# A change to a kernel

A Trainium2 kernel in Tile for eight cores. Each change is traced through the code before it is run; then its result is given, and at the end why.

## The reference

~~~python
import numpy as np
import jax
import jax.numpy as jnp
def _softmax(x, axis=-1):
    return jax.nn.softmax(x, axis=axis)
def _gelu(x):
    return jax.nn.gelu(x, approximate=True)
def _silu(x):
    return jax.nn.silu(x)
def _sigmoid(x):
    return jax.nn.sigmoid(x)
def _layernorm(x, axis=-1, eps=1e-05):
    m = jnp.mean(x, axis=axis, keepdims=True)
    v = jnp.var(x, axis=axis, keepdims=True)
    return (x - m) / jnp.sqrt(v + eps)
def _scatter_add(tgt, idx, src, axis=0):
    return tgt.at[idx].add(src)
def _segment_sum(src, seg, n):
    return jax.ops.segment_sum(src, seg, n)
kernel_name = 'mk_adaln_d1_jaxref_r4_f8030c'
def setup_float32(seed: int=0):
    np.random.seed(seed)
    _w = jnp.asarray
    def _L0_attn_setup():
        import jax, jax.numpy as jnp
        import numpy as np
        BATCH, SEQ, D_MODEL, D_STATE = (4, 1024, 512, 256)
        key = jax.random.key(0)
        kx, kb, kc = jax.random.split(key, 3)
        x = jax.random.normal(kx, (BATCH, SEQ, D_MODEL), dtype=jnp.float32)
        B = jax.random.normal(kb, (D_STATE, D_MODEL), dtype=jnp.float32) * 0.01
        C = jax.random.normal(kc, (D_MODEL, D_STATE), dtype=jnp.float32) * 0.01
        D = jnp.zeros((D_MODEL,), dtype=jnp.float32)
        return {'x': x, 'B': B, 'C': C, 'D': D}
    _L0_attn_in = _L0_attn_setup()
    def _L0_ffn_setup():
        import jax, jax.numpy as jnp
        import numpy as np
        E = 8
        K = 2
        DIM = 512
        INTER = 352
        N_SHARED = 2
        STD = 0.02
        key = jax.random.key(0)
        ks = jax.random.split(key, 9)
        B, S = (2, 512)
        return {'x': jax.random.normal(ks[0], (B, S, DIM), dtype=jnp.float32), 'gate_w': jax.random.normal(ks[1], (E, DIM), dtype=jnp.float32) * STD, 'router_bias': jnp.zeros((E,), dtype=jnp.float32), 'W1': jax.random.normal(ks[2], (E, DIM, INTER), dtype=jnp.float32) * STD, 'W3': jax.random.normal(ks[3], (E, DIM, INTER), dtype=jnp.float32) * STD, 'W2': jax.random.normal(ks[4], (E, INTER, DIM), dtype=jnp.float32) * STD, 'sw1': jax.random.normal(ks[5], (N_SHARED * INTER, DIM), dtype=jnp.float32) * STD, 'sw3': jax.random.normal(ks[6], (N_SHARED * INTER, DIM), dtype=jnp.float32) * STD, 'sw2': jax.random.normal(ks[7], (DIM, N_SHARED * INTER), dtype=jnp.float32) * STD}
    _L0_ffn_in = _L0_ffn_setup()
    _L0_c = _w((lambda *s: np.random.randn(*s).astype(np.float32) * 0.05)(1, 512))
    _L0_wmod = _w((lambda *s: np.random.randn(*s).astype(np.float32) * 0.05)(512, 6 * 512) * 512 ** (-0.5))
    _d = {'L0_attn_x': _L0_attn_in['x'], 'L0_attn_B': _L0_attn_in['B'], 'L0_attn_C': _L0_attn_in['C'], 'L0_attn_D': _L0_attn_in['D'], 'L0_ffn_gate_w': _L0_ffn_in['gate_w'], 'L0_ffn_router_bias': _L0_ffn_in['router_bias'], 'L0_ffn_W1': _L0_ffn_in['W1'], 'L0_ffn_W3': _L0_ffn_in['W3'], 'L0_ffn_W2': _L0_ffn_in['W2'], 'L0_ffn_sw1': _L0_ffn_in['sw1'], 'L0_ffn_sw3': _L0_ffn_in['sw3'], 'L0_ffn_sw2': _L0_ffn_in['sw2'], 'L0_c': _L0_c, 'L0_wmod': _L0_wmod}
    _x0 = _d['L0_attn_x']
    _d['L0_attn_x'] = jax.random.normal(jax.random.fold_in(jax.random.key(0), 1), (1, 2048, 512), dtype=_x0.dtype)
    del _x0
    return _d
def reference_float32(L0_attn_x, L0_attn_B, L0_attn_C, L0_attn_D, L0_ffn_gate_w, L0_ffn_router_bias, L0_ffn_W1, L0_ffn_W3, L0_ffn_W2, L0_ffn_sw1, L0_ffn_sw3, L0_ffn_sw2, L0_c, L0_wmod):
    def _L0_attn_ref(x, B, C, D):
        import jax, jax.numpy as jnp
        import numpy as np
        BATCH, SEQ, D_MODEL, D_STATE = (4, 1024, 512, 256)
        state = jnp.tanh(jnp.einsum('bsd,nd->bsn', x, B))
        return jnp.einsum('bsn,dn->bsd', state, C) + D * x
    def _L0_ffn_ref(x, gate_w, router_bias, W1, W3, W2, sw1, sw3, sw2):
        import jax, jax.numpy as jnp
        import numpy as np
        E = 8
        K = 2
        DIM = 512
        INTER = 352
        N_SHARED = 2
        STD = 0.02
        B, S, D = x.shape
        X = x.reshape(-1, D)
        T = X.shape[0]
        logits = jnp.einsum('td,ed->te', X, gate_w)
        scores = jax.nn.sigmoid(logits)
        sel = scores + router_bias[None, :]
        _, idx = jax.lax.top_k(sel, K)
        w = jnp.take_along_axis(scores, idx, axis=1)
        w = w / jnp.clip(jnp.sum(w, axis=-1, keepdims=True), 1e-12)
        gate_full = jnp.zeros((T, E), dtype=w.dtype).at[jnp.arange(T)[:, None], idx].set(w)
        h1 = jnp.einsum('td,edh->eth', X, W1)
        h3 = jnp.einsum('td,edh->eth', X, W3)
        y = jnp.einsum('eth,ehd->etd', jax.nn.silu(h1) * h3, W2)
        out = jnp.einsum('etd,te->td', y, gate_full)
        shared = jnp.einsum('th,dh->td', jax.nn.silu(jnp.einsum('td,hd->th', X, sw1)) * jnp.einsum('td,hd->th', X, sw3), sw2)
        out = out + shared
        return out.reshape(B, S, D)
    x = L0_attn_x
    mod = (_silu(L0_c) @ L0_wmod).reshape(L0_c.shape[0], 6, 1, -1)
    sa, ca, ga, sb, cb, gb = (mod[:, 0], mod[:, 1], mod[:, 2], mod[:, 3], mod[:, 4], mod[:, 5])
    ga = (2 * (ga >= 0) - 1) * jnp.maximum(jnp.abs(ga), 0.25)
    gb = (2 * (gb >= 0) - 1) * jnp.maximum(jnp.abs(gb), 0.25)
    h = _layernorm(x, axis=-1) * (1 + ca) + sa
    x = x + ga * _L0_attn_ref(h, L0_attn_B, L0_attn_C, L0_attn_D)
    h = _layernorm(x, axis=-1) * (1 + cb) + sb
    x = x + gb * _L0_ffn_ref(h, L0_ffn_gate_w, L0_ffn_router_bias, L0_ffn_W1, L0_ffn_W3, L0_ffn_W2, L0_ffn_sw1, L0_ffn_sw3, L0_ffn_sw2)
    return x
_drawn_inputs = setup_float32
def setup_float32(seed=0):
    import zlib
    import numpy as np
    out = dict(_drawn_inputs(seed))
    spreads = {'L0_attn_D': (0.0, 0.325), 'L0_ffn_router_bias': (0.0, 0.8)}
    factors = {'L0_attn_B': 6.532,
     'L0_attn_C': 6.521,
     'L0_ffn_gate_w': 8.0,
     'L0_ffn_W1': 7.96,
     'L0_ffn_W3': 7.806,
     'L0_ffn_W2': 7.794,
     'L0_ffn_sw1': 3.999,
     'L0_ffn_sw3': 3.911,
     'L0_ffn_sw2': 3.904}
    for name, (base, spread) in spreads.items():
        noise = np.random.default_rng([zlib.crc32(name.encode()), seed]).standard_normal(out[name].shape)
        drawn = base * np.exp(spread * noise) if base else spread * noise
        out[name] = jnp.asarray(drawn.astype(out[name].dtype))
    for name, factor in factors.items():
        out[name] = (out[name] * factor).astype(out[name].dtype)
    return out
def setup_inputs():
    return {k: jnp.asarray(v).astype(jnp.bfloat16) for k, v in setup_float32(0).items()}
def reference(**inputs):
    out = reference_float32(**{k: v.astype(jnp.float32) for k, v in inputs.items()})
    return jax.tree.map(lambda v: v.astype(jnp.bfloat16), out)
~~~

## The kernel

This version passes the check below.

~~~python
from concourse import mybir
import concourse.bass as bass
from concourse.libnrt import PhysicalAddress, get_dma_mask_from_physical, logical_to_physical_core_id
BF = mybir.dt.bfloat16
F32 = mybir.dt.float32
I32 = mybir.dt.int32
ACT = mybir.ActivationFunctionType
ALU = mybir.AluOpType
PE = mybir.EngineType.PE
ENGINES = {PE, mybir.EngineType.Activation, mybir.EngineType.DVE, mybir.EngineType.SP}
G8 = [list(range(8))]
T = 256
D = 512
E = 8
HID = 352
SH = 704
MO = (0, 128, 224)
def input_shard_spec():
    every = ("core_a", "core_b", "hbm")
    return {"L0_attn_x": (None, every, None), "L0_wmod": (None, every)}
def kernel(tc, ins, outs):
    nc = tc.nc
    v, s, g, pe = nc.vector, nc.scalar, nc.gpsimd, nc.tensor
    out = outs[0]
    with (
        tc.sbuf_pool(name="keep", bufs=1) as K,
        tc.sbuf_pool(name="work", bufs=3) as W,
        tc.psum_pool(name="ps", bufs=1) as PS,
        tc.manual_schedule(engines=ENGINES),
    ):
        banks = [PS.tile([128, 512], F32, name=f"bank{i}") for i in range(8)]
        def f2(i):
            return banks[i][:].rearrange("p (i f) -> p i f", i=2)
        def b4(i):
            return banks[i][:].bitcast(BF).rearrange("p (c f) -> p c f", c=4)
        c_sb = K.tile([128, 4], BF, name="c_sb")
        wm = K.tile([128, 4, 384], BF, name="wm")
        x_sb = K.tile([128, 2, D], BF, name="x_sb")
        b_sb = K.tile([128, 2, D], BF, name="b_sb")
        cc_sb = K.tile([128, 4, 256], BF, name="cc_sb")
        d_row = K.tile([4, 128], BF, name="d_row")
        gw_sb = K.tile([8, D], BF, name="gw_sb")
        rb_bc = K.tile([128, E], BF, name="rb_bc")
        sw1 = K.tile([128, 6, D], BF, name="sw1")
        sw3 = K.tile([128, 6, D], BF, name="sw3")
        sw2 = K.tile([128, 4, SH], BF, name="sw2")
        w1 = [K.tile([128, 4, HID], BF, name=f"w1_{e}") for e in range(E)]
        w3 = [K.tile([128, 4, HID], BF, name=f"w3_{e}") for e in range(E)]
        w2 = [K.tile([128, 3, D], BF, name=f"w2_{e}") for e in range(E)]
        ident = K.tile([128, 128], BF, name="ident")
        ones = K.tile([128, 128], BF, name="ones")
        upper = K.tile([128, 128], BF, name="upper")
        iota_r = K.tile([128, 256], BF, name="iota_r")
        iota_c = K.tile([128, 2], F32, name="iota_c")
        mhalf = K.tile([128, 2], F32, name="mhalf")
        warm = K.tile([128, 2], F32, name="warm")
        s.dma_start(out=c_sb[:], in_=ins["L0_c"][0].rearrange("(p k) -> p k", k=4))
        nc.sync.dma_start(out=wm[:], in_=ins["L0_wmod"][:, :].rearrange("(p k) n -> p k n", k=4))
        v.memset(warm[:], 0.0)
        s.activation(warm[:, 0:1], warm[:, 1:2], ACT.Sigmoid)
        nc.sync.dma_start(out=x_sb[:], in_=ins["L0_attn_x"][0].rearrange("(a p) d -> p a d", p=128))
        nc.sync.dma_start(out=b_sb[:], in_=ins["L0_attn_B"][:, :].rearrange("(a p) d -> p a d", p=128))
        nc.sync.dma_start(out=cc_sb[:], in_=ins["L0_attn_C"][:, :].rearrange("(a p) d -> p a d", p=128))
        s.dma_start(out=gw_sb[:], in_=ins["L0_ffn_gate_w"][:, :])
        s.dma_start(out=d_row[:], in_=ins["L0_attn_D"][:].rearrange("(c p) -> c p", p=128))
        s.dma_start(out=rb_bc[:], in_=ins["L0_ffn_router_bias"][:].unsqueeze(0).to_broadcast([128, E]))
        v.memset(ident[:], 0.0)
        g.affine_select(out=ident[:], in_=ident[:], compare_op=ALU.not_equal, fill=1.0, base=0, pattern=[[-1, 128]], channel_multiplier=1)
        v.memset(ones[:], 1.0)
        v.memset(mhalf[:], -0.5)
        g.affine_select(out=upper[:], in_=ones[:], compare_op=ALU.is_gt, fill=0.0, base=0, pattern=[[1, 128]], channel_multiplier=-1)
        g.iota(iota_r[:], pattern=[[1, 256]], base=1, channel_multiplier=0, allow_small_or_imprecise_dtypes=True)
        g.iota(iota_c[:], pattern=[[128, 2]], base=1, channel_multiplier=1, allow_small_or_imprecise_dtypes=True)
        v.memset(banks[0][:], 0.0)
        for e in range(E):
            v.memset(w2[e][0:32, 2, :], 0.0)
        def spin(n):
            for _ in range(n):
                pe.matmul(banks[7][:, 0:128], ones[:], ones[:], start=True, stop=True)
        sg = K.tile([128, 4], F32, name="sg")
        scf = K.tile([128, 4], F32, name="scf")
        sc = K.tile([128, 4, 2], BF, name="sc")
        s.activation(sg[:], c_sb[:], ACT.Sigmoid)
        v.tensor_tensor(scf[:], sg[:], c_sb[:], ALU.mult)
        v.tensor_copy(sc[:, :, 0], scf[:])
        v.tensor_tensor(sc[:, :, 1], scf[:], sc[:, :, 0], ALU.subtract)
        spin(24)
        mp = banks[0][:, 0:6].rearrange("p (q i) -> p q i", i=2)
        for q in range(3):
            for k in range(4):
                pe.matmul(mp[:, q, :], wm[:, k, q * 128:(q + 1) * 128], sc[:, k, :], start=(k == 0), stop=(k == 3))
        mine = K.tile([128, 3], F32, name="mine")
        mods = K.tile([128, 8, 3], F32, name="mods")
        v.tensor_reduce(mine[:], mp[:], mybir.AxisListType.X, ALU.add)
        with tc.collective(replica_groups=G8, shared_outs=[mods[:]], sems=1) as cc:
            (recv,) = cc.sems
            inc = cc.remote_dma_broadcast_einops(mods[:], mine[:], remote_sem=recv, repeat="R p f -> S p R f")
            cc.wait_inc(recv, inc, acquire=[mods[:]])
        st1 = K.tile([128, 2, 6], F32, name="st1")
        mv1 = K.tile([128, 2, 2], F32, name="mv1")
        rs1 = K.tile([128, 2], F32, name="rs1")
        nm1 = K.tile([128, 2], F32, name="nm1")
        xf = K.tile([128, 2, D], F32, name="xf")
        xhi = K.tile([128, 2, D], BF, name="xhi")
        xlo = K.tile([128, 2, D], BF, name="xlo")
        def rstd(js, mv, rs, nm):
            v.tensor_scalar(rs[:, js], mv[:, js, 1], 1e-5, None, ALU.add)
            g.tensor_tensor(rs[:, js], rs[:, js], mhalf[:, js], ALU.pow)
            v.scalar_tensor_tensor(nm[:, js], mv[:, js, 0], -1.0, rs[:, js], ALU.mult, ALU.mult)
        hold = v.bn_stats(st1[:, 0, :], x_sb[:, 0, :])
        v.bn_stats(st1[:, 1, :], x_sb[:, 1, :])
        for j in range(2):
            v.bn_aggr(mv1[:, j, :], st1[:, j, :])
        rstd(slice(0, 2), mv1, rs1, nm1)
        def after(dma, inst):
            tc.add_manual_dep(dma.ins, inst.ins.name, mybir.DependencyInfo(mybir.DependencyClass.Sync, mybir.DependencyReason.DATA), reason="the broadcast first")
        for t, n in ((sw1, "L0_ffn_sw1"), (sw3, "L0_ffn_sw3")):
            q = nc.sync.dma_start(out=t[:, 0:5, :], in_=ins[n][0:640, :].rearrange("(a p) d -> p a d", p=128))
            if t is sw1:
                after(q, hold)
            nc.sync.dma_start(out=t[0:64, 5, :], in_=ins[n][640:704, :])
        nc.sync.dma_start(out=sw2[:], in_=ins["L0_ffn_sw2"][:, :].rearrange("(a p) h -> p a h", p=128))
        for e in range(E):
            nc.sync.dma_start(out=w1[e][:], in_=ins["L0_ffn_W1"][e].rearrange("(c p) h -> p c h", p=128))
            nc.sync.dma_start(out=w3[e][:], in_=ins["L0_ffn_W3"][e].rearrange("(c p) h -> p c h", p=128))
        for e in range(E):
            nc.sync.dma_start(out=w2[e][:, 0:2, :], in_=ins["L0_ffn_W2"][e, 0:256, :].rearrange("(c p) d -> p c d", p=128))
            nc.sync.dma_start(out=w2[e][32:128, 2, :], in_=ins["L0_ffn_W2"][e, 256:352, :])
        def flip(i, src, js=(0, 1)):
            pt = b4(i)
            for j in js:
                for c in range(4):
                    pe.transpose(pt[:, c, j * 128:(j + 1) * 128], src[:, j, c * 128:(c + 1) * 128], ident[:])
            return pt
        bT = K.tile([128, 4, 256], BF, name="bT")
        spin(8)
        s.copy(bT[:], flip(1, b_sb))
        gwT = K.tile([128, 4, E], BF, name="gwT")
        d_f = K.tile([128, 4], F32, name="d_f")
        pt = banks[0][:, 16:64].bitcast(BF)
        for c in range(4):
            pe.transpose(pt[:, c * E:(c + 1) * E], gw_sb[:, c * 128:(c + 1) * 128], ident[0:8, 0:8])
        pe.transpose(pt[:, 32:36], d_row[:], ident[0:4, 0:4])
        v.tensor_copy(gwT[:], pt[:, 0:32].rearrange("p (c e) -> p c e", c=4))
        v.tensor_copy(d_f[:], pt[:, 32:36])
        cT = K.tile([128, 2, D], BF, name="cT")
        pt = banks[2][:].bitcast(BF).rearrange("p (n d) -> p n d", n=2)
        for n in range(2):
            for c in range(4):
                pe.transpose(pt[:, n, c * 128:(c + 1) * 128], cc_sb[:, c, n * 128:(n + 1) * 128], ident[:])
        for j in range(2):
            v.tensor_scalar(xhi[:, j, :], x_sb[:, j, :], mv1[:, j, 0:1], rs1[:, j:j + 1], ALU.subtract, ALU.mult)
            s.activation(xf[:, j, :], x_sb[:, j, :], ACT.Identity, bias=nm1[:, j:j + 1], scale=rs1[:, j:j + 1])
        v.tensor_copy(cT[:], pt)
        xhiT = K.tile([128, 4, T], BF, name="xhiT")
        xloT = K.tile([128, 4, T], BF, name="xloT")
        xcT = K.tile([128, 4, T], BF, name="xcT")
        v.tensor_copy(xhiT[:], flip(3, xhi))
        for j in range(2):
            v.tensor_tensor(xlo[:, j, :], xf[:, j, :], xhi[:, j, :], ALU.subtract)
        dD = K.tile([128, 4, 128], BF, name="dD")
        for c in range(4):
            v.tensor_scalar(dD[:, c, :], ident[:], d_f[:, c:c + 1], None, ALU.mult)
        parts = (xhiT, xcT, xloT)
        pr = f2(5)
        def pre(i):
            for n in range(2):
                for c in range(4):
                    pe.matmul(pr[:, n, :], bT[:, c, n * 128:(n + 1) * 128], parts[i][:, c, :], start=(i == 0 and c == 0 and n == 0), stop=(i == 2 and c == 3), skip_group_check=True)
        def skip(i):
            for j in range(2):
                for c in range(4):
                    pe.matmul(banks[6 + j][:, c * 128:(c + 1) * 128], parts[i][:, c, j * 128:(j + 1) * 128], dD[:, c, :], start=(i == 0 and c == 0), stop=False, skip_group_check=True)
        pre(0)
        m6 = mods[:].rearrange("p r f -> p (r f)").rearrange("p (j c) -> p j c", c=4)
        for c in range(4):
            if c < 3:
                v.tensor_scalar(xcT[:, c, :], xhiT[:, c, :], m6[:, 1, c:c + 1], m6[:, 0, c:c + 1], ALU.mult, ALU.add)
            else:
                s.activation(xcT[:, c, :], xhiT[:, c, :], ACT.Identity, bias=m6[:, 0, c:c + 1], scale=m6[:, 1, c:c + 1])
        s.copy(xloT[:], flip(4, xlo))
        skip(0)
        pre(1)
        pre(2)
        swT = [K.tile([128, 4, SH], BF, name=f"swT{i}") for i in range(2)]
        def turn13(i, c, bk, copy):
            pt = banks[bk][:].bitcast(BF)
            t = (sw1, sw3)[i]
            for a in range(6):
                hp = 128 if a < 5 else 64
                pe.transpose(pt[:, a * 128:a * 128 + hp], t[0:hp, a, c * 128:(c + 1) * 128], ident[0:hp, 0:hp])
            copy(swT[i][:, c, :], pt[:, 0:SH])
        sw2T = K.tile([128, 6, D], BF, name="sw2T")
        def turn2(a, bk, copy):
            pt = banks[bk][:].bitcast(BF).rearrange("p (i d) -> p i d", i=2)
            for i in range(2):
                hp = 128 if a + i < 5 else 64
                for c in range(4):
                    pe.transpose(pt[0:hp, i, c * 128:(c + 1) * 128], sw2[:, c, (a + i) * 128:(a + i) * 128 + hp], ident[:])
            if a < 4:
                copy(sw2T[:, a:a + 2, :], pt)
            else:
                copy(sw2T[:, 4, :], pt[:, 0, :])
                copy(sw2T[0:64, 5, :], pt[0:64, 1, :])
        skip(1)
        skip(2)
        sgn = K.tile([128, 2, 4], F32, name="sgn")
        gab = K.tile([128, 2, 4], F32, name="gab")
        gh = K.tile([128, 2, 2, 4], BF, name="gh")
        v.tensor_scalar(sgn[:], m6[:, 2::3, :], 0.0, 2.0, ALU.is_ge, ALU.mult)
        v.scalar_tensor_tensor(gab[:], m6[:, 2::3, :], -1.0, m6[:, 2::3, :], ALU.mult, ALU.max)
        v.tensor_scalar(gab[:], gab[:], 0.25, None, ALU.max)
        v.scalar_tensor_tensor(gab[:], sgn[:], -1.0, gab[:], ALU.add, ALU.mult)
        v.tensor_copy(gh[:, 0], gab[:])
        v.tensor_tensor(gh[:, 1], gab[:], gh[:, 0], ALU.subtract)
        g_bc = K.tile([128, 2, D], F32, name="g_bc")
        def spread(i, bk):
            for c in range(4):
                for h in range(2):
                    pe.matmul(banks[bk][:, c * 128:(c + 1) * 128], gh[:, h, i, c:c + 1].to_broadcast([128, 128]), ident[:], start=(h == 0), stop=(h == 1))
            s.copy(g_bc[:, i, :], banks[bk][:])
        stf = K.tile([128, 2, T], F32, name="stf")
        shi = K.tile([128, 2, T], BF, name="shi")
        slo = K.tile([128, 2, T], BF, name="slo")
        for n in range(2):
            s.activation(stf[:, n, :], pr[:, n, :], ACT.Tanh)
            v.tensor_copy(shi[:, n, :], stf[:, n, :])
            v.tensor_tensor(slo[:, n, :], stf[:, n, :], shi[:, n, :], ALU.subtract)
        spread(0, 1)
        turn13(0, 0, 2, s.copy)
        turn13(0, 1, 3, v.tensor_copy)
        one_c = K.tile([128, 4], F32, name="one_c")
        gmf = K.tile([128, 4, E], F32, name="gmf")
        gm = K.tile([128, 2, 4, E], BF, name="gm")
        sbp = K.tile([128, 2, 4], BF, name="sbp")
        x1 = K.tile([128, 2, D], F32, name="x1")
        st2 = K.tile([128, 2, 6], F32, name="st2")
        mv2 = K.tile([128, 2, 2], F32, name="mv2")
        rs2 = K.tile([128, 2], F32, name="rs2")
        nm2 = K.tile([128, 2], F32, name="nm2")
        for j in range(2):
            for n in range(2):
                for i, st in enumerate((shi, slo)):
                    pe.matmul(banks[6 + j][:], st[:, n, j * 128:(j + 1) * 128], cT[:, n, :], start=False, stop=(i == 1 and n == 1), skip_group_check=True)
        turn13(0, 2, 4, s.copy)
        turn13(0, 3, 5, s.copy)
        spread(1, 1)
        for c in range(4):
            turn13(1, c, 2 + c, s.copy if c < 3 else v.tensor_copy)
        for j in range(2):
            v.tensor_tensor(x1[:, j, :], banks[6 + j][:], g_bc[:, 0, :], ALU.mult)
            v.tensor_tensor(x1[:, j, :], x1[:, j, :], x_sb[:, j, :], ALU.add)
            v.bn_stats(st2[:, j, :], x1[:, j, :])
            v.bn_aggr(mv2[:, j, :], st2[:, j, :])
            rstd(slice(j, j + 1), mv2, rs2, nm2)
        v.tensor_scalar(one_c[:], m6[:, 4, :], 1.0, None, ALU.add)
        v.tensor_tensor(gmf[:], gwT[:], one_c[:].unsqueeze(2).to_broadcast([128, 4, E]), ALU.mult)
        v.tensor_copy(gm[:, 0], gmf[:])
        v.tensor_tensor(gm[:, 1], gmf[:], gm[:, 0], ALU.subtract)
        v.tensor_copy(sbp[:, 0, :], m6[:, 3, :])
        v.tensor_tensor(sbp[:, 1, :], m6[:, 3, :], sbp[:, 0, :], ALU.subtract)
        x2f, x2hi, x2lo, x2hiT, x2loT = xf, xhi, xlo, xhiT, xloT
        for j in range(2):
            s.activation(x2f[:, j, :], x1[:, j, :], ACT.Identity, bias=nm2[:, j:j + 1], scale=rs2[:, j:j + 1])
            v.tensor_scalar(x2hi[:, j, :], x1[:, j, :], mv2[:, j, 0:1], rs2[:, j:j + 1], ALU.subtract, ALU.mult)
        for j in range(2):
            v.tensor_tensor(x2lo[:, j, :], x2f[:, j, :], x2hi[:, j, :], ALU.subtract)
        turn2(0, 2, s.copy)
        turn2(2, 3, s.copy)
        turn2(4, 4, s.copy)
        h2T = K.tile([128, 4, T], BF, name="h2T")
        pt = flip(5, x2hi)
        for c in range(4):
            if c % 2 == 0:
                v.tensor_scalar(h2T[:, c, :], pt[:, c, :], one_c[:, c:c + 1], m6[:, 3, c:c + 1], ALU.mult, ALU.add)
            else:
                s.activation(h2T[:, c, :], pt[:, c, :], ACT.Identity, bias=m6[:, 3, c:c + 1], scale=one_c[:, c:c + 1])
        v.tensor_copy(x2hiT[:], pt)
        s.copy(x2loT[:], flip(6, x2lo))
        ss = K.tile([128, 6, T], BF, name="ss")
        sls = {}
        def up(a):
            hp = 128 if a < 5 else 64
            p = f2(1 + a)
            for i in range(2):
                for c in range(4):
                    pe.matmul(p[0:hp, i, :], swT[i][:, c, a * 128:a * 128 + hp], h2T[:, c, :], start=(c == 0), stop=(c == 3))
        def up_silu(a):
            hp = 128 if a < 5 else 64
            sls[a] = W.tile([128, T], BF, name="sl")
            s.activation(sls[a][0:hp, :], f2(1 + a)[0:hp, 0, :], ACT.Silu)
        def up_mul(a):
            hp = 128 if a < 5 else 64
            v.tensor_tensor(ss[0:hp, a, :], sls.pop(a)[0:hp, :], f2(1 + a)[0:hp, 1, :], ALU.mult)
        scores = K.tile([128, 2, E], F32, name="scores")
        lg = banks[0][:, 64:64 + 16].rearrange("p (j e) -> p j e", j=2)
        up(0)
        up(1)
        for j in range(2):
            tj = slice(j * 128, (j + 1) * 128)
            ops = []
            for c in range(4):
                ops += [(sbp[:, h, c:c + 1].to_broadcast([128, 128]), gwT[:, c, :]) for h in range(2)]
            for c in range(4):
                ops += [(x2hiT[:, c, tj], gm[:, 0, c, :]), (x2hiT[:, c, tj], gm[:, 1, c, :])]
            for c in range(4):
                ops += [(x2loT[:, c, tj], gm[:, 0, c, :])]
            for q, (l, r) in enumerate(ops):
                pe.matmul(lg[:, j, :], l, r, start=(q == 0), stop=(q == len(ops) - 1))
        s.activation(scores[:], lg, ACT.Sigmoid)
        s.activation(warm[:, 0:1], scores[:, 0, 0:1], ACT.Silu)
        sel = K.tile([128, 2, E], F32, name="sel")
        top = K.tile([128, 2, 8], F32, name="top")
        mask = K.tile([128, 2, E], F32, name="mask")
        maskb = K.tile([128, 2, E], BF, name="maskb")
        gates = K.tile([128, 2, E], F32, name="gates")
        gateb = K.tile([128, 2, E], BF, name="gateb")
        den = K.tile([128, 2], F32, name="den")
        posm = K.tile([128, 2, E], F32, name="posm")
        posb = K.tile([128, 2, E], BF, name="posb")
        v.tensor_tensor(sel[:], scores[:], rb_bc[:].unsqueeze(1).to_broadcast([128, 2, E]), ALU.add)
        for j in range(2):
            v.max(top[:, j, :], sel[:, j, :])
        for j in range(2):
            v.tensor_scalar(mask[:, j, :], sel[:, j, :], top[:, j, 1:2], None, ALU.is_ge)
        v.tensor_copy(maskb[:], mask[:])
        up(2)
        up(3)
        p = banks[0][:, 96:112].rearrange("p (j e) -> p j e", j=2)
        pc = banks[0][:, 128:136]
        for j in range(2):
            pe.matmul(pc, ones[:], maskb[:, j, :], start=(j == 0), stop=(j == 1))
        pe.matmul(p[:, 0, :], upper[:], maskb[:, 0, :], start=True, stop=True)
        pe.matmul(p[:, 1, :], ones[:], maskb[:, 0, :], start=True, stop=False)
        pe.matmul(p[:, 1, :], upper[:], maskb[:, 1, :], start=False, stop=True)
        up_silu(0)
        up_silu(1)
        up_mul(0)
        cnt = K.tile([1, 3, E], I32, name="cnt")
        cntf = K.tile([1, 2, E], F32, name="cntf")
        v.tensor_scalar(cnt[:, 0, :], pc[0:1, :], 1.0, None, ALU.max)
        v.scalar_tensor_tensor(posm[:], p, 1.0, mask[:], ALU.add, ALU.mult)
        for i, lim in enumerate((0.0, 128.0)):
            v.tensor_scalar(cntf[:, i, :], pc[0:1, :], lim, 255.0, ALU.is_gt, ALU.mult)
        v.tensor_scalar(cnt[:, 1:3, :], cntf[:], 1.0, None, ALU.add)
        PT = K.tile([128, 2, E, 256], BF, name="PT")
        def onehot(e):
            for j in range(2):
                v.tensor_scalar(PT[:, j, e, :], iota_r[:], posm[:, j, e:e + 1], None, ALU.is_equal)
        onehot(0)
        up_mul(1)
        for a in (2, 3):
            up_silu(a)
            up_mul(a)
        up(4)
        up(5)
        h2 = K.tile([128, 2, D], BF, name="h2")
        pt = banks[7][:].bitcast(BF).rearrange("p (j d) -> p j d", j=2)
        for j in range(2):
            for c in range(4):
                pe.transpose(pt[:, j, c * 128:(c + 1) * 128], h2T[:, c, j * 128:(j + 1) * 128], ident[:])
        s.copy(h2[:], pt)
        for a in (4, 5):
            up_silu(a)
        onehot(1)
        for a in (4, 5):
            up_mul(a)
        v.tensor_copy(posb[:], posm[:])
        v.tensor_tensor(gates[:], scores[:], mask[:], ALU.mult)
        v.tensor_reduce(den[:], gates[:], mybir.AxisListType.X, ALU.add)
        v.tensor_scalar(den[:], den[:], 1e-12, None, ALU.max)
        v.reciprocal(den[:], den[:])
        for j in range(2):
            v.tensor_scalar(gateb[:, j, :], gates[:, j, :], den[:, j:j + 1], None, ALU.mult)
        _, regs = nc.values_load_multi_w_load_instructions(
            cnt[:].rearrange("o a e -> o (a e)"), engines=(PE,), min_val=1, max_val=256,
            skip_runtime_bounds_check_because="clamped to 1..256 on the Vector engine: a count of 256 tokens, or 1 / 256")
        shp = []
        for i in range(3 * E):
            a = pe.shape_register(i)
            pe.move_shape([a], [[(1, regs[i])]])
            shp.append(a)
        n_sh, y_sh = shp[0:E], (shp[E:2 * E], shp[2 * E:])
        ring = {"l": list(range(7)), "n": 0}
        def nb():
            b = ring["l"][ring["n"] % len(ring["l"])]
            ring["n"] += 1
            return b
        accs = [7, None]
        def shared2(dh):
            for a in range(6):
                hp = 128 if a < 5 else 64
                for t in range(2):
                    pe.matmul(f2(accs[dh])[:, t, :], ss[0:hp, a, t * 128:(t + 1) * 128], sw2T[0:hp, a, dh * 256:dh * 256 + 256], start=(a == 0 and t == 0), stop=False, skip_group_check=True)
        posbc = x2f[:].rearrange("p j d -> p (j d)").bitcast(BF).rearrange("p (e t) -> p e t", e=E)
        S = K.tile([128, 2, E, T], BF, name="S")
        gslot = K.tile([128, E, 2], F32, name="gslot")
        def slots(e2):
            p = f2(nb())
            for i in range(2):
                for j in range(2):
                    pe.matmul(p[:, i, j * 128:(j + 1) * 128], posb[:, j, 2 * e2 + i:2 * e2 + i + 1].to_broadcast([128, 128]), ident[:], start=True, stop=True)
            es = slice(2 * e2, 2 * e2 + 2)
            s.copy(posbc[:, es, :], p)
            for j in range(2):
                v.tensor_scalar(S[:, j, es, :], posbc[:, es, :], iota_c[:, j:j + 1], None, ALU.is_equal)
        se = []
        for t in (sw1, sw3):
            flat = t[:].rearrange("p a d -> p (a d)")
            se += [flat[:, i * 768:(i + 1) * 768].rearrange("p (m n) -> p m n", m=3) for i in range(4)]
        hgs = {}
        def gather(e):
            hg = hgs[e] = W.tile([128, 4, 256], BF, name="hg")
            for c2 in range(2):
                p = f2(nb())
                for i in range(2):
                    c = 2 * c2 + i
                    for j in range(2):
                        pe.matmul(p[:, i, :].shape_from_register(n_sh[e]), h2[:, j, c * 128:(c + 1) * 128], PT[:, j, e, :].shape_from_register(n_sh[e]), start=(j == 0), stop=(j == 1))
                (v.tensor_copy if c2 else s.copy)(hg[:, 2 * c2:2 * c2 + 2, :], p)
        def expand(e):
            hg = hgs[e]
            for m in range(3):
                p = f2(nb())
                for i, w in enumerate((w1, w3)):
                    for c in range(4):
                        pe.matmul(p[:, i, :].shape_from_register(n_sh[e]), w[e][:, c, MO[m]:MO[m] + 128], hg[:, c, :].shape_from_register(n_sh[e]), start=(c == 0), stop=(c == 3))
                sl = W.tile([128, 256], BF, name="sl")
                s.activation(sl[:], p[:, 0, :], ACT.Silu)
                v.tensor_tensor(se[e][:, m, :], sl[:], p[:, 1, :], ALU.mult)
        gather(0)
        gather(1)
        shared2(0)
        onehot(2)
        for e in range(E):
            expand(e)
            if e + 2 < E:
                gather(e + 2)
            if e + 3 < E:
                onehot(e + 3)
            if 1 <= e < 5:
                slots(e - 1)
        pbk = nb()
        p = banks[pbk][:, 0:16].rearrange("p (e j) -> p e j", j=2)
        for e in range(E):
            for j in range(2):
                for i in range(2):
                    pe.matmul(p[:, e, j:j + 1], PT[:, i, e, j * 128:(j + 1) * 128], gateb[:, i, e:e + 1], start=(i == 0), stop=(i == 1))
        v.tensor_copy(gslot[:], p)
        accs[1] = nb()
        shared2(1)
        order = [nb() for _ in range(6)]
        ring["l"], ring["n"] = [b for b in order if b != accs[1]], 0
        ys = {}
        def contract(dh, e):
            ds = slice(dh * 256, dh * 256 + 256)
            y = ys[dh, e] = W.tile([128, 2, 256], BF, name="y", bufs=6)
            p = f2(nb())
            for j in range(2):
                for k in range(3):
                    pe.matmul(p[:, j, :].shape_from_register(y_sh[j][e]), se[e][:, k, j * 128:(j + 1) * 128], w2[e][:, k, ds].shape_from_register(y_sh[j][e]), start=(k == 0), stop=(k == 2))
            s.activation(y[:, 0, :], p[:, 0, :], ACT.Copy, scale=gslot[:, e, 0:1])
            v.tensor_scalar(y[:, 1, :], p[:, 1, :], gslot[:, e, 1:2], None, ALU.mult)
        def combine(dh, e):
            y = ys.pop((dh, e))
            for j in range(2):
                for t in range(2):
                    pe.matmul(f2(accs[dh])[:, t, :].shape_from_register(y_sh[j][e]), S[:, j, e, t * 128:(t + 1) * 128], y[:, j, :].shape_from_register(y_sh[j][e]), start=False, stop=(e == 7 and j == 1), skip_group_check=True)
        def send(dh):
            ds = slice(dh * 256, dh * 256 + 256)
            fin = K.tile([128, 2, 256], BF, name=f"fin{dh}")
            for t in range(2):
                tmp = W.tile([128, 256], F32, name="tmp")
                v.tensor_tensor(tmp[:], f2(accs[dh])[:, t, :], g_bc[:, 1, ds], ALU.mult)
                v.tensor_tensor(fin[:, t, :], tmp[:], x1[:, t, ds], ALU.add)
            rows = out[0, :, ds].rearrange("(r t p) d -> p (r t) d", r=8, p=128)
            got = every[dh]
            for arm in tc.SwitchCoreId([mybir.EngineType.Pool, mybir.EngineType.SP]):
                rank = arm.logical % 8
                phys = [logical_to_physical_core_id(arm.logical - rank + r, arm.node_id_4, trn_type="TRN2") for r in range(8)]
                lanes = [get_dma_mask_from_physical(p, phys[0]) for p in phys]
                if rank:
                    to = PhysicalAddress.from_phys(phys[0], node_id=arm.node_id_4)
                    cc.remote_dma(got[:, rank - 1].rearrange("p t f -> p (t f)"), fin[:].rearrange("p t f -> p (t f)"), remote_sem=cc.sems[dh], pid=to.pnc, routing_id=to.rid, dma_engine_mask=lanes[rank])
                else:
                    if dh == 0:
                        cc.wait_entry_barrier(synchronizes=[got[:]])
                    nc.sync.dma_start(out=rows[:, 0:2, :], in_=fin[:])
                    cc.wait_inc(cc.sems[dh], sum(m.bit_count() for m in lanes[1:]), acquire=[got[:]])
                    nc.sync.dma_start(out=rows[:, 2:16, :], in_=got[:].rearrange("p r t d -> p (r t) d"))
        every = [K.tile([128, 7, 2, 256], BF, name=f"every{dh}") for dh in range(2)]
        cc_cm = tc.collective(replica_groups=G8, shared_outs=[t[:] for t in every], sems=2)
        cc = cc_cm.__enter__()
        steps = [(dh, e) for dh in range(2) for e in range(E)]
        AHEAD = 4
        for st in steps[:AHEAD]:
            contract(*st)
        for i, st in enumerate(steps):
            if i + AHEAD < len(steps):
                contract(*steps[i + AHEAD])
            combine(*st)
            if st[1] == E - 1:
                send(st[0])
        cc_cm.__exit__(None, None, None)
~~~

## The check

Each version is built for the chip and then run in the instruction-level simulator with its race detector on. The run must end, and the outputs must be finite and agree with the reference within bounds. A version can fail by a data race, a semaphore race, a deadlock, NaN or inf, wrong values, a read of memory that it has not written, or a refusal by the build. The simulator fills memory that was never written with NaN and refuses most reads of bytes that still belong to an earlier tile. Tile gives a tile its slot at its first write; tiles of one tag take their slots in the order in which the code first writes them, while other ready work may be reordered; a deadlock over slots is found when the kernel is built.

## Change 1, to the kernel above

~~~diff
--- before.py
+++ after.py
@@ -103,15 +103,16 @@
         xf = K.tile([128, 2, D], F32, name="xf")
         xhi = K.tile([128, 2, D], BF, name="xhi")
         xlo = K.tile([128, 2, D], BF, name="xlo")
-        def rstd(js, mv, rs, nm):
+        def rstd(js, mv, rs):
             v.tensor_scalar(rs[:, js], mv[:, js, 1], 1e-5, None, ALU.add)
             g.tensor_tensor(rs[:, js], rs[:, js], mhalf[:, js], ALU.pow)
+        def shift(js, mv, rs, nm):
             v.scalar_tensor_tensor(nm[:, js], mv[:, js, 0], -1.0, rs[:, js], ALU.mult, ALU.mult)
         hold = v.bn_stats(st1[:, 0, :], x_sb[:, 0, :])
         v.bn_stats(st1[:, 1, :], x_sb[:, 1, :])
         for j in range(2):
             v.bn_aggr(mv1[:, j, :], st1[:, j, :])
-        rstd(slice(0, 2), mv1, rs1, nm1)
+        rstd(slice(0, 2), mv1, rs1)
         def after(dma, inst):
             tc.add_manual_dep(dma.ins, inst.ins.name, mybir.DependencyInfo(mybir.DependencyClass.Sync, mybir.DependencyReason.DATA), reason="the broadcast first")
         for t, n in ((sw1, "L0_ffn_sw1"), (sw3, "L0_ffn_sw3")):
@@ -143,24 +144,39 @@
         pe.transpose(pt[:, 32:36], d_row[:], ident[0:4, 0:4])
         v.tensor_copy(gwT[:], pt[:, 0:32].rearrange("p (c e) -> p c e", c=4))
         v.tensor_copy(d_f[:], pt[:, 32:36])
+        dD = K.tile([128, 4, 128], BF, name="dD")
+        for c in range(4):
+            v.tensor_scalar(dD[:, c, :], ident[:], d_f[:, c:c + 1], None, ALU.mult)
         cT = K.tile([128, 2, D], BF, name="cT")
         pt = banks[2][:].bitcast(BF).rearrange("p (n d) -> p n d", n=2)
         for n in range(2):
             for c in range(4):
                 pe.transpose(pt[:, n, c * 128:(c + 1) * 128], cc_sb[:, c, n * 128:(n + 1) * 128], ident[:])
-        for j in range(2):
-            v.tensor_scalar(xhi[:, j, :], x_sb[:, j, :], mv1[:, j, 0:1], rs1[:, j:j + 1], ALU.subtract, ALU.mult)
-            s.activation(xf[:, j, :], x_sb[:, j, :], ACT.Identity, bias=nm1[:, j:j + 1], scale=rs1[:, j:j + 1])
-        v.tensor_copy(cT[:], pt)
+        cTp = pt
+        shift(slice(0, 2), mv1, rs1, nm1)
         xhiT = K.tile([128, 4, T], BF, name="xhiT")
         xloT = K.tile([128, 4, T], BF, name="xloT")
         xcT = K.tile([128, 4, T], BF, name="xcT")
-        v.tensor_copy(xhiT[:], flip(3, xhi))
-        for j in range(2):
-            v.tensor_tensor(xlo[:, j, :], xf[:, j, :], xhi[:, j, :], ALU.subtract)
-        dD = K.tile([128, 4, 128], BF, name="dD")
-        for c in range(4):
-            v.tensor_scalar(dD[:, c, :], ident[:], d_f[:, c:c + 1], None, ALU.mult)
+        def flip2(dst, src, bks):
+            pts = []
+            for h, bk in enumerate(bks):
+                pt = b4(bk)
+                for j in range(2):
+                    for c in (2 * h, 2 * h + 1):
+                        pe.transpose(pt[:, c, j * 128:(j + 1) * 128], src[:, j, c * 128:(c + 1) * 128], ident[:])
+                pts.append(pt)
+            return pts
+        def evict2(dst, pts):
+            v.tensor_copy(dst[:, 0:2, :], pts[0][:, 0:2, :])
+            s.copy(dst[:, 2:4, :], pts[1][:, 2:4, :])
+        for j in range(2):
+            v.tensor_scalar(xhi[:, j, :], x_sb[:, j, :], mv1[:, j, 0:1], rs1[:, j:j + 1], ALU.subtract, ALU.mult)
+            s.activation(xf[:, j, :], x_sb[:, j, :], ACT.Identity, bias=nm1[:, j:j + 1], scale=rs1[:, j:j + 1])
+        spin(6)
+        evict2(xhiT, flip2(xhiT, xhi, (3, 4)))
+        g.tensor_tensor(xlo[:, 0, :], xf[:, 0, :], xhi[:, 0, :], ALU.subtract)
+        v.tensor_tensor(xlo[:, 1, :], xf[:, 1, :], xhi[:, 1, :], ALU.subtract)
+        s.copy(cT[:], cTp)
         parts = (xhiT, xcT, xloT)
         pr = f2(5)
         def pre(i):
@@ -178,8 +194,8 @@
                 v.tensor_scalar(xcT[:, c, :], xhiT[:, c, :], m6[:, 1, c:c + 1], m6[:, 0, c:c + 1], ALU.mult, ALU.add)
             else:
                 s.activation(xcT[:, c, :], xhiT[:, c, :], ACT.Identity, bias=m6[:, 0, c:c + 1], scale=m6[:, 1, c:c + 1])
-        s.copy(xloT[:], flip(4, xlo))
         skip(0)
+        evict2(xloT, flip2(xloT, xlo, (2, 3)))
         pre(1)
         pre(2)
         swT = [K.tile([128, 4, SH], BF, name=f"swT{i}") for i in range(2)]
@@ -228,74 +244,81 @@
             v.tensor_tensor(slo[:, n, :], stf[:, n, :], shi[:, n, :], ALU.subtract)
         spread(0, 1)
         turn13(0, 0, 2, s.copy)
-        turn13(0, 1, 3, v.tensor_copy)
         one_c = K.tile([128, 4], F32, name="one_c")
         gmf = K.tile([128, 4, E], F32, name="gmf")
         gm = K.tile([128, 2, 4, E], BF, name="gm")
         sbp = K.tile([128, 2, 4], BF, name="sbp")
-        x1 = K.tile([128, 2, D], F32, name="x1")
-        st2 = K.tile([128, 2, 6], F32, name="st2")
-        mv2 = K.tile([128, 2, 2], F32, name="mv2")
-        rs2 = K.tile([128, 2], F32, name="rs2")
-        nm2 = K.tile([128, 2], F32, name="nm2")
-        for j in range(2):
-            for n in range(2):
-                for i, st in enumerate((shi, slo)):
-                    pe.matmul(banks[6 + j][:], st[:, n, j * 128:(j + 1) * 128], cT[:, n, :], start=False, stop=(i == 1 and n == 1), skip_group_check=True)
-        turn13(0, 2, 4, s.copy)
-        turn13(0, 3, 5, s.copy)
-        spread(1, 1)
-        for c in range(4):
-            turn13(1, c, 2 + c, s.copy if c < 3 else v.tensor_copy)
-        for j in range(2):
-            v.tensor_tensor(x1[:, j, :], banks[6 + j][:], g_bc[:, 0, :], ALU.mult)
-            v.tensor_tensor(x1[:, j, :], x1[:, j, :], x_sb[:, j, :], ALU.add)
-            v.bn_stats(st2[:, j, :], x1[:, j, :])
-            v.bn_aggr(mv2[:, j, :], st2[:, j, :])
-            rstd(slice(j, j + 1), mv2, rs2, nm2)
         v.tensor_scalar(one_c[:], m6[:, 4, :], 1.0, None, ALU.add)
         v.tensor_tensor(gmf[:], gwT[:], one_c[:].unsqueeze(2).to_broadcast([128, 4, E]), ALU.mult)
         v.tensor_copy(gm[:, 0], gmf[:])
         v.tensor_tensor(gm[:, 1], gmf[:], gm[:, 0], ALU.subtract)
         v.tensor_copy(sbp[:, 0, :], m6[:, 3, :])
         v.tensor_tensor(sbp[:, 1, :], m6[:, 3, :], sbp[:, 0, :], ALU.subtract)
+        x1 = K.tile([128, 2, D], F32, name="x1")
+        st2 = K.tile([128, 2, 6], F32, name="st2")
+        mv2 = K.tile([128, 2, 2], F32, name="mv2")
+        rs2 = K.tile([128, 2], F32, name="rs2")
+        nm2 = K.tile([128, 2], F32, name="nm2")
+        for j in range(2):
+            for n in range(2):
+                for i, st in enumerate((shi, slo)):
+                    pe.matmul(banks[6 + j][:], st[:, n, j * 128:(j + 1) * 128], cT[:, n, :], start=False, stop=(i == 1 and n == 1), skip_group_check=True)
+        turn13(0, 1, 3, s.copy)
+        turn13(0, 2, 4, s.copy)
+        turn13(0, 3, 5, s.copy)
+        spread(1, 1)
         x2f, x2hi, x2lo, x2hiT, x2loT = xf, xhi, xlo, xhiT, xloT
-        for j in range(2):
+        def residual(j):
+            v.tensor_tensor(x1[:, j, :], banks[6 + j][:], g_bc[:, 0, :], ALU.mult)
+            v.tensor_tensor(x1[:, j, :], x1[:, j, :], x_sb[:, j, :], ALU.add)
+        def moments(j):
+            v.bn_stats(st2[:, j, :], x1[:, j, :])
+            v.bn_aggr(mv2[:, j, :], st2[:, j, :])
+            rstd(slice(j, j + 1), mv2, rs2)
+        def high(j):
+            shift(slice(j, j + 1), mv2, rs2, nm2)
+            v.tensor_scalar(x2hi[:, j, :], x1[:, j, :], mv2[:, j, 0:1], rs2[:, j:j + 1], ALU.subtract, ALU.mult)
             s.activation(x2f[:, j, :], x1[:, j, :], ACT.Identity, bias=nm2[:, j:j + 1], scale=rs2[:, j:j + 1])
-            v.tensor_scalar(x2hi[:, j, :], x1[:, j, :], mv2[:, j, 0:1], rs2[:, j:j + 1], ALU.subtract, ALU.mult)
-        for j in range(2):
-            v.tensor_tensor(x2lo[:, j, :], x2f[:, j, :], x2hi[:, j, :], ALU.subtract)
-        turn2(0, 2, s.copy)
-        turn2(2, 3, s.copy)
-        turn2(4, 4, s.copy)
+        residual(0)
+        moments(0)
+        residual(1)
+        turn13(1, 0, 2, s.copy)
+        turn13(1, 1, 3, s.copy)
+        high(0)
+        moments(1)
+        turn13(1, 2, 4, s.copy)
+        turn13(1, 3, 5, s.copy)
+        g.tensor_tensor(x2lo[:, 0, :], x2f[:, 0, :], x2hi[:, 0, :], ALU.subtract)
+        high(1)
+        v.tensor_tensor(x2lo[:, 1, :], x2f[:, 1, :], x2hi[:, 1, :], ALU.subtract)
         h2T = K.tile([128, 4, T], BF, name="h2T")
-        pt = flip(5, x2hi)
+        pts = flip2(x2hiT, x2hi, (5, 6))
         for c in range(4):
-            if c % 2 == 0:
-                v.tensor_scalar(h2T[:, c, :], pt[:, c, :], one_c[:, c:c + 1], m6[:, 3, c:c + 1], ALU.mult, ALU.add)
+            if c < 2:
+                v.tensor_scalar(h2T[:, c, :], pts[0][:, c, :], one_c[:, c:c + 1], m6[:, 3, c:c + 1], ALU.mult, ALU.add)
             else:
-                s.activation(h2T[:, c, :], pt[:, c, :], ACT.Identity, bias=m6[:, 3, c:c + 1], scale=one_c[:, c:c + 1])
-        v.tensor_copy(x2hiT[:], pt)
-        s.copy(x2loT[:], flip(6, x2lo))
+                s.activation(h2T[:, c, :], pts[1][:, c, :], ACT.Identity, bias=m6[:, 3, c:c + 1], scale=one_c[:, c:c + 1])
+        evict2(x2hiT, pts)
+        evict2(x2loT, flip2(x2loT, x2lo, (7, 1)))
         ss = K.tile([128, 6, T], BF, name="ss")
         sls = {}
+        UP = (2, 3, 4, 5, 6, 1)
         def up(a):
             hp = 128 if a < 5 else 64
-            p = f2(1 + a)
+            p = f2(UP[a])
             for i in range(2):
                 for c in range(4):
                     pe.matmul(p[0:hp, i, :], swT[i][:, c, a * 128:a * 128 + hp], h2T[:, c, :], start=(c == 0), stop=(c == 3))
         def up_silu(a):
             hp = 128 if a < 5 else 64
             sls[a] = W.tile([128, T], BF, name="sl")
-            s.activation(sls[a][0:hp, :], f2(1 + a)[0:hp, 0, :], ACT.Silu)
+            s.activation(sls[a][0:hp, :], f2(UP[a])[0:hp, 0, :], ACT.Silu)
         def up_mul(a):
             hp = 128 if a < 5 else 64
-            v.tensor_tensor(ss[0:hp, a, :], sls.pop(a)[0:hp, :], f2(1 + a)[0:hp, 1, :], ALU.mult)
+            v.tensor_tensor(ss[0:hp, a, :], sls.pop(a)[0:hp, :], f2(UP[a])[0:hp, 1, :], ALU.mult)
         scores = K.tile([128, 2, E], F32, name="scores")
         lg = banks[0][:, 64:64 + 16].rearrange("p (j e) -> p j e", j=2)
         up(0)
-        up(1)
         for j in range(2):
             tj = slice(j * 128, (j + 1) * 128)
             ops = []
@@ -324,8 +347,8 @@
         for j in range(2):
             v.tensor_scalar(mask[:, j, :], sel[:, j, :], top[:, j, 1:2], None, ALU.is_ge)
         v.tensor_copy(maskb[:], mask[:])
+        up(1)
         up(2)
-        up(3)
         p = banks[0][:, 96:112].rearrange("p (j e) -> p j e", j=2)
         pc = banks[0][:, 128:136]
         for j in range(2):
@@ -336,7 +359,9 @@
         up_silu(0)
         up_silu(1)
         up_mul(0)
-        cnt = K.tile([1, 3, E], I32, name="cnt")
+        counts = K.tile([1, 3 * E + 1], I32, name="counts")
+        cnt = counts[:, 0:3 * E].rearrange("o (a e) -> o a e", e=E)
+        v.memset(counts[:, 3 * E:], 1)
         cntf = K.tile([1, 2, E], F32, name="cntf")
         v.tensor_scalar(cnt[:, 0, :], pc[0:1, :], 1.0, None, ALU.max)
         v.scalar_tensor_tensor(posm[:], p, 1.0, mask[:], ALU.add, ALU.mult)
@@ -349,6 +374,7 @@
                 v.tensor_scalar(PT[:, j, e, :], iota_r[:], posm[:, j, e:e + 1], None, ALU.is_equal)
         onehot(0)
         up_mul(1)
+        up(3)
         for a in (2, 3):
             up_silu(a)
             up_mul(a)
@@ -363,6 +389,9 @@
         for a in (4, 5):
             up_silu(a)
         onehot(1)
+        turn2(0, 2, s.copy)
+        turn2(2, 3, s.copy)
+        turn2(4, 4, s.copy)
         for a in (4, 5):
             up_mul(a)
         v.tensor_copy(posb[:], posm[:])
@@ -373,15 +402,13 @@
         for j in range(2):
             v.tensor_scalar(gateb[:, j, :], gates[:, j, :], den[:, j:j + 1], None, ALU.mult)
         _, regs = nc.values_load_multi_w_load_instructions(
-            cnt[:].rearrange("o a e -> o (a e)"), engines=(PE,), min_val=1, max_val=256,
+            counts[:], engines=(PE,), min_val=1, max_val=256,
             skip_runtime_bounds_check_because="clamped to 1..256 on the Vector engine: a count of 256 tokens, or 1 / 256")
-        shp = []
-        for i in range(3 * E):
-            a = pe.shape_register(i)
-            pe.move_shape([a], [[(1, regs[i])]])
-            shp.append(a)
-        n_sh, y_sh = shp[0:E], (shp[E:2 * E], shp[2 * E:])
-        ring = {"l": list(range(7)), "n": 0}
+        n_sh, y_sh = {}, ({}, {})
+        def extent(to, e, i):
+            to[e] = pe.shape_register(i * E + e)
+            pe.move_shape([to[e]], [[(regs[3 * E], regs[i * E + e])]])
+        ring = {"l": [5, 6, 0, 1, 2, 3, 4], "n": 0}
         def nb():
             b = ring["l"][ring["n"] % len(ring["l"])]
             ring["n"] += 1
@@ -403,13 +430,14 @@
             es = slice(2 * e2, 2 * e2 + 2)
             s.copy(posbc[:, es, :], p)
             for j in range(2):
-                v.tensor_scalar(S[:, j, es, :], posbc[:, es, :], iota_c[:, j:j + 1], None, ALU.is_equal)
+                g.tensor_scalar(S[:, j, es, :], posbc[:, es, :], iota_c[:, j:j + 1], None, ALU.is_equal)
         se = []
         for t in (sw1, sw3):
             flat = t[:].rearrange("p a d -> p (a d)")
             se += [flat[:, i * 768:(i + 1) * 768].rearrange("p (m n) -> p m n", m=3) for i in range(4)]
         hgs = {}
         def gather(e):
+            extent(n_sh, e, 0)
             hg = hgs[e] = W.tile([128, 4, 256], BF, name="hg")
             for c2 in range(2):
                 p = f2(nb())
@@ -420,6 +448,8 @@
                 (v.tensor_copy if c2 else s.copy)(hg[:, 2 * c2:2 * c2 + 2, :], p)
         def expand(e):
             hg = hgs[e]
+            for j in range(2):
+                extent(y_sh[j], e, 1 + j)
             for m in range(3):
                 p = f2(nb())
                 for i, w in enumerate((w1, w3)):
@@ -430,10 +460,11 @@
                 v.tensor_tensor(se[e][:, m, :], sl[:], p[:, 1, :], ALU.mult)
         gather(0)
         gather(1)
-        shared2(0)
         onehot(2)
         for e in range(E):
             expand(e)
+            if e == 0:
+                shared2(0)
             if e + 2 < E:
                 gather(e + 2)
             if e + 3 < E:
@@ -459,8 +490,11 @@
             for j in range(2):
                 for k in range(3):
                     pe.matmul(p[:, j, :].shape_from_register(y_sh[j][e]), se[e][:, k, j * 128:(j + 1) * 128], w2[e][:, k, ds].shape_from_register(y_sh[j][e]), start=(k == 0), stop=(k == 2))
-            s.activation(y[:, 0, :], p[:, 0, :], ACT.Copy, scale=gslot[:, e, 0:1])
-            v.tensor_scalar(y[:, 1, :], p[:, 1, :], gslot[:, e, 1:2], None, ALU.mult)
+            for j in range(2):
+                if e % 2:
+                    v.tensor_scalar(y[:, j, :], p[:, j, :], gslot[:, e, j:j + 1], None, ALU.mult)
+                else:
+                    s.activation(y[:, j, :], p[:, j, :], ACT.Copy, scale=gslot[:, e, j:j + 1])
         def combine(dh, e):
             y = ys.pop((dh, e))
             for j in range(2):
~~~

### Trace

**Step 1. Inventory, in diff order.**
- `rstd` loses its `nm` line, which becomes `shift`.
- `dD` is built earlier. The cT eviction moves to Scalar, after the xhi work, as `s.copy(cT[:], cTp)`.
- `flip2`/`evict2` split a transpose over two banks: xhi (3,4), xlo (2,3), x2hi (5,6), x2lo (7,1).
- `xlo[:, 0]` and `x2lo[:, 0]` are computed on GpSimd. `spin(6)` writes bank 7.
- The gate constants move up. The residual becomes `residual`/`moments`/`high`, with turn13 interleaved.
- `up` uses banks `UP = (2,3,4,5,6,1)`, and up(1) and up(3) move later. turn2 moves behind the up stage.
- `cnt` becomes a view of `counts` [1,25], whose last word is 1. Shape registers are set lazily by `extent`.
- The ring starts `[5,6,0,1,2,3,4]`. S is computed on GpSimd. shared2(0) follows expand(0). contract's evictions are split by e parity.

**Step 2. First normalization.** Is `nm1` written before use? `shift(slice(0, 2), mv1, rs1, nm1)` stands above the loop whose `bias=nm1[:, j:j + 1]` reads it, and `rs1` comes from the earlier `rstd`. `dD` reads `d_f`, copied two lines above it. Both reads have a producer earlier in the text, which Tile's dependency tracking turns into waits.

**Step 3. Banks 2, 3, 4 in the first half.** b4 is [128,4,256] bf16, which is 2048 bytes. For h=0 columns c=0,1 are written and `pts[0][:, 0:2, :]` is read; for h=1 columns c=2,3 are written and `pts[1][:, 2:4, :]` is read. No unwritten half is read. Bank 2 holds cTp until `s.copy(cT[:], cTp)`; xlo's transposes into bank 2 come later in the text, so they wait for it. Bank 3 is emptied of xhiT by `v.tensor_copy(dst[:, 0:2, :], ...)` before xlo's second half enters it.

**Step 4. Open accumulations.** Can `spin(6)` or the transposes clear bits of an open group? spin writes bank 7 before `skip(0)`, whose c=0 matmul has start=True. The xlo transposes sit between skip(0) and pre(1), while groups are open in banks 5, 6 and 7, but they touch banks 2 and 3 only. The Trainium skill's PSUM page puts the clearing at one bank by written quadrants, so the groups survive. xloT is complete before pre(2) reads it.

**Step 5. GpSimd operands.** `g.tensor_tensor(xlo[:, 0, :], xf..., xhi..., subtract)` and its x2lo twin use SBUF only. `g.tensor_scalar(S..., posbc..., iota_c...)` also uses SBUF only: `posbc` is x2f's memory, filled by `s.copy(posbc[:, es, :], p)`. So nothing gives GpSimd a PSUM operand. Pool is not in ENGINES, so its work may be reordered, but only among ready instructions. The posbc write over x2f needs the x2lo reads finished, and these are earlier accesses to the same tile. posbc has 8·256·2 = 4096 bytes and x2f has 2·512·4 = 4096.

**Step 6. Residual.** j=0: bank 6 times g_bc, plus x, bn, pow on GpSimd, then residual(1), then `high(0)` with `shift` before the `s.activation`. j=1 repeats this. x2hi aliases xhi, whose transposes and xlo reads are earlier. Bank 6 was read by residual(0) and bank 7 by residual(1) before the x2hi and x2lo transposes reuse them. Bank 5's turn13(1,3) is copied before x2hi enters. Bank 1's spread(1) is copied before x2lo enters.

**Step 7. up banks.** up(0..5) use 2,3,4,5,6,1. Banks 2, 3 and 4 come from turn13, which is evicted. Bank 5 comes from x2hi, read by the h2T line and evict2; bank 6 likewise on Scalar; bank 1 comes from x2lo. turn2 reuses 2,3,4 after up_mul(0), (1), (2), all printed above it. Tag "sl" has 3 slots: silu 0,1 are live together, then 2, then 3, then 4,5, so at most 2 are live. The h2 transposes into bank 7 follow evict2 of x2lo.

**Step 8. Registers.** `counts` is 24+1 words: cnt[:,0] fills 8, cnt[:,1:3] fills 16, and the memset fills word 24, so all 25 words are written before the load. Each shape pair becomes (1 from register, count), the same runtime values as `(1, regs[i])`. n_sh[e] is set in gather(e), before expand(e); y_sh is set in expand(e), before contract and combine. Indices i·8+e cover 0..23 once each. How the builder handles a register in the pair's first place, whose declared range is 1..256, is in no printed line; the Trainium skill does not say.

**Step 9. Stale columns under dynamic extents.** The evictions read all 256 columns while only n are written. Is any such bank unwritten or non-finite?
- gather(0) on 5,6: full fp32 from up(3), up(4).
- gather(1) on 0,1: bank 0 was memset whole. Bank 1 has up(5) on partitions 0–63; on 64–127 it holds spread(1) fp32 and x2lo pairs.
- expand(0) on 2,3,4: bf16 pairs from turn2, and in bank 4's half i=1, partitions 64–127, up(2) results.

A bf16 pair read as fp32 takes its exponent from the upper element, so it is finite and of weight size. These columns end in slots where PT is zero, so gslot is 0 and the product is 0.

**Step 10. Ring.** Calls before pbk: 16 + 24 + 4 = 44; 44 mod 7 = 2 gives bank 0. accs[1] gets index 45, bank 1. order gets 46..51: banks 2,3,4,5,6,0, six banks without 1 or 7. shared2(0) uses bank 7 after h2's copy; its start=True is the first in that bank, and combine continues with start=False. ss and sw2T are complete by then. se overwrites sw1/sw3 after all turn13 reads.

**Step 11. Slots and order.** hg: at expand(e) e and e+1 are live, then e+2 arrives, so at most 3 of 3. y: five live of 6. Every wait points backwards in the text, so no cycle forms. In contract, both parities write y[:,0] and y[:,1] with gslot column j, the same values as before. The output collective is unchanged.

**Step 12. Forecast.** No fault was found. The riskiest new access is the full-width read of banks whose last content is now turn2's pairs; it is closed by the complete earlier writes and by gslot's zeros. What remains open is the builder's view of a register step and of the GpSimd compare. A pass is expected.

Verdict before the run: it passes the check (chance of passing: 84 in 100).

### Result

The version passed the check.

## Why change 1 passed

A near version gave wrong values:

~~~text
AssertionError: relative error 1.012149e-01 > 2e-2
assert 0.10121494783199915 < 0.02
~~~

From that version to this one:

~~~diff
--- before.py
+++ after.py
@@ -375,8 +375,8 @@
         onehot(0)
         up_mul(1)
+        up(3)
         for a in (2, 3):
             up_silu(a)
             up_mul(a)
-        up(3)
         up(4)
         up(5)
~~~

The place that could most easily have broken is the moved `up(3)`. It fills bank 5 (`UP[3]`), which `up_silu(3)` and `up_mul(3)` read inside `for a in (2, 3):`. The change puts `up(3)` after `up_mul(1)` and before that loop, so both reads see the shared-expert products for rows 384 to 511.

In the near version `up(3)` stood after the loop. Both reads then met bank 5's older bytes. The first half held bf16 x2hi transposes. The second held the end of `turn13(1, 3, 5, s.copy)`, whose 704 bf16 fill 1408 bytes, followed by 640 bytes of `pr`.

All of this was written, finite, and in the same `banks[5]` tile. That fits the message: no NaN, no refused read and no race, only "relative error 1.012149e-01". The late `up(3)` merely follows those reads, and its products reach no output. `ss[:, 3, :]` is wrong, and `shared2` carries it into both output halves. The message names no tensor, but moving this line is the only difference.

The rule is Tile's: it orders a tile's dependent reads and writes as the text writes them, so a consumer printed before its producer gets the previous contents.

The trace in hindsight. Step 7 came nearest: it maps `UP` and checks bank handovers, but never sets `up(3)` against `up_silu(3)`, the order the near version shows to matter. Step 12 names another access as riskiest.

Step 10 is false in "its start=True is the first in that bank": `spin` and `skip(0)` start groups in bank 7 earlier. It is the first matmul of its own accumulation there.

The recount otherwise agrees: 16 + 24 + 4 = 44 ring calls, bank 0 for `pbk`, bank 1 for `accs[1]`, 25 words in `counts`.

Step 8 left the register in the shape pair's first place to the unseen builder. The pass settles that for build and simulator, and likewise the GpSimd compare. A run on the chip: not run.

To carry over. When a stage that fills a reused PSUM bank is moved, check that each fill still stands before the loop that reads that bank. Older finite bytes in the same tile give wrong values with no race or NaN.
